# A change to a kernel

A Trainium2 kernel in raw Bass for eight cores. Each change is traced through the code before it is run; then its result is given, and at the end why.

## The inputs

The reference program's inputs, by name, type and shape, before any split over the cores:

~~~text
x: float32 [64, 64, 64, 32]
L0_conv_w1r: float32 [32, 32, 16, 16, 16]
L0_conv_w1i: float32 [32, 32, 16, 16, 16]
L0_conv_w2r: float32 [32, 32, 16, 16, 16]
L0_conv_w2i: float32 [32, 32, 16, 16, 16]
L0_conv_w3r: float32 [32, 32, 16, 16, 16]
L0_conv_w3i: float32 [32, 32, 16, 16, 16]
L0_conv_w4r: float32 [32, 32, 16, 16, 16]
L0_conv_w4i: float32 [32, 32, 16, 16, 16]
L1_conv_grid: float32 [12]
L1_conv_W: float32 [32, 8]
L2_conv_W: float32 [4, 3, 3, 32, 32]
L2_conv_b: float32 [4, 32]
L3_conv_W: float32 [32, 32, 32, 32]
~~~

## The kernel

This version passes the check below. Parts that the changes do not touch are left out, as marked.

~~~python
from contextlib import ExitStack
import concourse.bass as bass
from concourse import mybir
F32 = mybir.dt.float32
BF16 = mybir.dt.bfloat16
ALU = mybir.AluOpType
ACT = mybir.ActivationFunctionType
AX_X = mybir.AxisListType.X
D = H = W = 64
C = 32
G = 16
PAIR = 2
NP = D // PAIR
CORES = 8
OWN = D // CORES
OP = OWN // PAIR
PARTS = 2
PART_PAIRS = OP // PARTS
M = 16
KH = 2 * M
KHP = M + 1
KW = M
M3 = 32
KNOTS, BASES, ORDER = 12, 8, 3
# ... lines 25 to 35 left out
    def sb(self, name, shape, dt=F32):
        return self.ctx.enter_context(self.nc.sbuf_tensor(f"{self.tag}_{name}", shape, dt, side=self.side))
    def ps(self, name, cols=512):
        return self.ctx.enter_context(self.nc.psum_tensor(f"{self.tag}_{name}", [128, cols], F32))
    def sem(self, name):
        return self.ctx.enter_context(self.nc.semaphore(f"{self.tag}_{name}"))
# ... lines 42 to 102 left out
def row_variance_tensor(pe, st, i):
    pe.wait_ge(st.s_sq, i + 1)
    for d2 in range(PAIR):
        ins = pe.matmul(st.pv[:, d2 * 32:d2 * 32 + 32], st.var[:, d2, :],
# ... lines 107 to 113 left out
        self.bn = [pl.sb(f"bn{p}", [128, G, 6]) for p in range(2)]
        self.sums = pl.sb("sums", [128, 2, G])
        self.avg_in = pl.sem("avg_in")
        self.minus_mean = [pl.sb(f"minus_mean{p}", [128, G]) for p in range(2)]
        self.dev = pl.sb("dev", [128, G, 2])
        self.dev2 = pl.sb("dev2", [128, G, 2])
        self.sq2 = pl.sb("sq2", [128, G, 2])
        self.ve = pl.sb("ve", [128, 2, G])
        self.turned = [pl.sb(f"turned{p}", [128, PAIR * G]) for p in range(2)]
        self.root = [pl.sb(f"root{p}", [128, PAIR]) for p in range(4)]
        self.rstd = pl.sb("rstd", [128, PAIR, 2 * G])
        self.mhalf = pl.sb("mhalf", [128, PAIR])
        self.avg = pl.sb("avg", [128, 128])
        self.pmv = pl.ps("pmv")[:, 0:2 * G]
        self.s_bn, self.s_ms, self.s_pmv = pl.sem("s_bn"), pl.sem("s_ms"), pl.sem("s_pmv")
        self.s_mean, self.s_dev, self.s_dev2 = pl.sem("s_mean"), pl.sem("s_dev"), pl.sem("s_dev2")
        self.s_sq2, self.s_sq = pl.sem("s_sq2"), pl.sem("s_sq")
        self.s_ve, self.s_turn, self.s_root = pl.sem("s_ve"), pl.sem("s_turn"), pl.sem("s_root")
        self.s_rstd, self.s_mh = pl.sem("s_rstd"), pl.sem("s_mh")
class Layer0:
    QUARTER = NP // 4
# ... lines 135 to 146 stand in the diff
        self.w_in = [pl.sem(f"w_in{p}") for p in range(self.FIRST)]
        self.fd, self.ed = pl.sb("fd", [128, 128]), pl.sb("ed", [128, 2, 128])
        self.diag = pl.sb("diag", [128, 8])
        self.tables_in = pl.sem("tables_in")
        self.z_out = [pl.sem(f"z_out{p}") for p in range(self.ZBUFS)]
        self.read = 0
    def read_back(self, eng, spectra_dram, lo, hi, cut=0, cuts=1):
        for p in range(self.ZBUFS):
            eng.wait_ge(self.z_out[p], 64 * ((hi + self.ZBUFS - 1 - p) // self.ZBUFS))
        quarter, width = lo // self.QUARTER, KW * 1024 // cuts
# ... lines 157 to 174 stand in the diff
        turn, slot = divmod(half - self.FIRST, self.RING)
        return slot, (half - self.FIRST if turn == 0 else half - self.RING), turn + 2
    def weights_of(self, half):
        slot = self.place(half)[0]
        return self.once[slot - self.RING] if slot >= self.RING else self.w_buf[slot]
    def load_weights(self, eng, half):
        eng.dma_start(self.weights_of(half)[:, :], self.weights[half]).then_inc(self.w_in[self.place(half)[0]], 16)
    def load_piece(self, eng, half, piece):
        eng.dma_start(self.weights_of(half)[piece::self.PIECES], self.weights[half][piece::self.PIECES]
                      ).then_inc(self.w_in[self.place(half)[0]], 16)
    def loaded(self, half):
        slot, _, times = self.place(half)
        return self.w_in[slot], 16 * (self.PIECES + times - 1)
def phase_forward(nc, x, consts, spectra_dram, l0):
    with ExitStack() as ctx:
        pl = Places(nc, ctx, "A")
        BUFS = 5
        last, (once, turned) = l0.w_buf[l0.EARLY], l0.once
        X = [once[:, 0:ROW], once[:, ROW:2 * ROW], last[:, 0:ROW], last[:, ROW:2 * ROW], pl.sb("x4", [128, ROW])[:]]
# ... lines 194 to 200 stand in the diff
        P_z = [[pl.ps(f"pz{p}{half}") for half in range(2)] for p in range(2)]
        st = ForwardStats(pl)
        s_const = pl.sem("const")
        x_in = [pl.sem(f"x_in{p}") for p in range(BUFS)]
        z_out = l0.z_out
        s_xn = {"act": pl.sem("xn_act"), "pool": pl.sem("xn_pool")}
        s_h, s_rows, s_w, s_z = pl.sem("h"), pl.sem("rows"), pl.sem("w"), pl.sem("z")
        xv = x.rearrange("(n d) h w c -> n h d (w c)", d=PAIR)
        block = ctx.enter_context(nc.Block())
        STEPS = NP + 3
        BANKS = [(0, 6), (6, 11), (11, 16)]
        ON_ACT = 8
        PIECE_AT = {2 + 7 * i // 4: divmod(i, l0.PIECES) for i in range(l0.EARLY * l0.PIECES)}
        READ_AT = {hi + 4 + cut: (hi - l0.QUARTER, hi, cut) for hi in (8, 16, 24) for cut in range(4)}
        def store(eng, n, signs):
            p, (quarter, at) = n % ZBUFS, divmod(n, l0.QUARTER)
            eng.wait_ge(s_z, 2 * (n + 1))
# ... lines 218 to 227 stand in the diff
                sp.dma_start(X[s % BUFS], xv[s]).then_inc(x_in[s % BUFS], 16)
            load(0)
            sp.dma_start(st.avg[:], consts["avg"]).then_inc(st.avg_in, 16)
            load(1)
            for dst, name in ((fh, "fh0"), (fw, "fw0")):
                sp.dma_start(dst[:], consts[name]).then_inc(s_const, 16)
            load(2)
            for s in range(STEPS):
                if s + 3 < NP:
                    if s + 3 >= BUFS:
                        for e in s_xn.values():
                            sp.wait_ge(e, s + 3 - BUFS + 1)
                    load(s + 3)
                if s == 4:
                    for dst, name in ((l0.fd, "fd0"), (l0.ed, "ed0"), (l0.diag, "diag8")):
                        sp.dma_start(dst[:], consts[name]).then_inc(l0.tables_in, 16)
                if NP - 2 <= s <= NP:
                    for e in s_xn.values():
# ... lines 246 to 273 stand in the diff
                lo, hi = BANKS[b]
                act.wait_ge(s_h, len(BANKS) * n + b + 1)
                if b == 0 and n >= 2:
                    act.wait_ge(s_w, n - 1)
                act.activation(rows[n % 2][:, lo:hi].rearrange("p g r n -> p (g r n)"),
                               P_h[b][:, 0:(hi - lo) * 2 * PAIR * KHP], ACT.Copy).then_inc(s_rows, 1)
            for s in range(NP + 1):
                if s >= 1:
                    keep_rows(s - 1, 0)
                if s < NP:
                    act.wait_ge(st.s_mean, s + 1)
                    if s >= 2:
                        act.wait_ge(s_h, len(BANKS) * (s - 1))
                    for g in range(ON_ACT):
                        ins = act.activation(XN[s % 2][:, g * 128:g * 128 + 128].rearrange("p (c w) -> p c w", c=2),
                                             X[s % BUFS].rearrange("p (w g c) -> p g c w", g=G, c=2)[:, g],
                                             ACT.Identity, bias=st.minus_mean[s % 2][:, g:g + 1])
                    ins.then_inc(s_xn["act"], 1)
# ... lines 292 to 298 stand in the diff
                pool.wait_ge(st.s_turn, n + 1)
                if n >= 4:
                    pool.wait_ge(st.s_rstd, PAIR * (n - 3))
                pool.tensor_tensor(st.root[n % 4][:], st.turned[n % 2][:, 0:PAIR], st.mhalf[:], ALU.pow).then_inc(st.s_root, 1)
            pool.memset(st.mhalf[:], -0.5).then_inc(st.s_mh, 1)
            pool.wait_ge(st.s_mh, 1)
            for n in range(NP):
                pool.wait_ge(st.s_mean, n + 1)
                if n >= 2:
                    pool.wait_ge(s_h, len(BANKS) * (n - 1))
                pool.tensor_tensor(XN[n % 2][:, ON_ACT * 128:].rearrange("p (g c w) -> p g c w", c=2, w=W),
                                   X[n % BUFS].rearrange("p (w g c) -> p g c w", g=G, c=2)[:, ON_ACT:],
                                   st.minus_mean[n % 2][:, ON_ACT:].unsqueeze(2).unsqueeze(3)
                                   .broadcast_to([128, G - ON_ACT, 2, W]), ALU.add).then_inc(s_xn["pool"], 1)
                if n >= 1:
                    root(n - 1)
            root(NP - 1)
        @block.vector
        def _(dve):
            def spectra(m):
                p = m % ZBUFS
                dve.wait_ge(st.s_root, m + 1)
                if m >= 1:
                    dve.wait_ge(s_z, 2 * m)
                for d2 in range(PAIR):
                    dve.transpose(st.rstd[:, d2], st.root[m % 4][:, d2:d2 + 1].broadcast_to([128, 2 * G])
# ... lines 325 to 334 stand in the diff
            for s in range(STEPS):
                k, m = s - 1, s - 3
                if s < NP:
                    dve.wait_ge(x_in[s % BUFS], 16 * (s // BUFS + 1))
                    xg = X[s % BUFS].rearrange("p (w g c) -> p g w c", g=G, c=2)
                    for g in range(G):
                        ins = dve.bn_stats(st.bn[s % 2][:, g, :], xg[:, g])
                    ins.then_inc(st.s_bn, 1)
                    dve.wait_ge(st.s_bn, s + 1)
                    dve.tensor_tensor(st.sums[:, 0], st.bn[s % 2][:, :, 1], st.bn[s % 2][:, :, 4], ALU.add).then_inc(st.s_ms, 1)
                if m >= 0:
                    spectra(m)
                if s <= NP:
                    dve.wait_ge(st.s_pmv, s + 1)
                if s < NP:
                    dve.tensor_tensor(st.dev[:, :, :], st.bn[s % 2][:, :, 1::3], st.pmv[:, 0:G].unsqueeze(2).broadcast_to([128, G, 2]),
                                      ALU.subtract).then_inc(st.s_dev, 1)
                if 0 <= k < NP:
                    if k >= 1:
                        dve.wait_ge(st.s_turn, k)
                    dve.tensor_scalar(st.ve[:], st.pmv[:, G:2 * G].unsqueeze(1).broadcast_to([128, 2, G]), 1.0 / W, EPS,
                                      ALU.mult, ALU.add).then_inc(st.s_ve, 1)
                if s < NP:
# ... lines 358 to 360 left out
                if 0 <= k < NP:
# ... lines 362 to 365 left out
                if s < NP:
                    dve.wait_ge(st.s_dev2, s + 1)
                    dve.tensor_tensor(st.sq2[:, :, :], st.dev2[:, :, :], st.bn[s % 2][:, :, 2::3], ALU.add).then_inc(st.s_sq2, 1)
                    if s >= 2:
                        for e in s_xn.values():
# ... lines 371 to 375 left out
        def _(pe):
            pe.wait_ge(st.avg_in, 16)
            def averages(s):
                lo, hi = (0 if s < NP else G), (2 * G if s >= 1 else G)
                if s < NP:
# ... lines 381 to 387 left out
                pe.matmul(st.pmv[:, lo:hi], st.avg[:, :], st.sums[:].rearrange("p a g -> p (a g)")[:, lo:hi],
                          start=True, stop=True).then_inc(st.s_pmv, 1)
            def over_h(n, b):
                if b == 0:
                    pe.wait_ge(s_xn["act"], n + 1)
                    pe.wait_ge(s_xn["pool"], n + 1)
                if n >= 1:
                    pe.wait_ge(s_rows, len(BANKS) * (n - 1) + b + 1)
                lo, hi = BANKS[b]
                width = 2 * PAIR * KHP
                for g in range(lo, hi):
                    ins = pe.matmul(P_h[b][:, (g - lo) * width:(g - lo + 1) * width], XN[n % 2][:, g * 128:g * 128 + 128],
                                    fh[:, :], start=True, stop=True)
                ins.then_inc(s_h, 1)
            def over_w(n):
                pe.wait_ge(s_rows, len(BANKS) * (n + 1))
                if n >= 2:
                    pe.wait_ge(s_z, 2 * (n - 1))
                for half in range(2):
                    for ri in range(2):
                        ins = pe.matmul(P_z[n % 2][half][:, 0:8 * PAIR * KHP], fw[:, ri, :],
                                        rows[n % 2][:, half * 8:half * 8 + 8, ri], start=(ri == 0), stop=(ri == 1))
                ins.then_inc(s_w, 1)
            for s in range(NP + 2):
                if s <= NP:
                    averages(s)
                if s == 1:
                    pe.wait_ge(s_const, 32)
                if 1 <= s <= NP:
                    over_h(s - 1, 0)
                if s >= 2:
                    over_w(s - 2)
# ... lines 420 to 430 stand in the diff
        R = [pl.sb(f"r{p}", [128, 4, 2, C]) for p in range(2)]
        Y = [(pl, Places(nc, ctx, "B", side="right"))[p].sb(f"y{p}", [128, 2, 4, 4, C]) for p in range(2)]
        P_d = pl.ps("pd", 2 * 512)
        P_m = [pl.ps(f"pm{p}", 2 * 512) for p in range(2)]
        P_y = [pl.ps(f"py{p}") for p in range(2)]
        s_zero = [pl.sem(f"zero{p}") for p in range(2)]
        s_turned, s_f, s_mm, s_cross = pl.sem("turned"), pl.sem("f"), pl.sem("mm"), pl.sem("cross")
        s_r, s_b, s_y = pl.sem("r"), pl.sem("b"), pl.sem("y")
# ... lines 439 to 445 stand in the diff
            eng.wait_ge(s_y, 8 * g + 8)
            for kg in groups:
                eng.dma_start(dst[g, kg], Y[g % 2][kg * 32:kg * 32 + 2 * OWN].rearrange("p h k w o -> p h k (w o)")
                              ).then_inc(y_out[g % 2], 16)
        def operands(eng, copy, share, kw):
            eng.wait_ge(s_f, kw + 1)
            if kw < 2:
                eng.wait_ge(s_zero[kw], 1)
            else:
                eng.wait_ge(s_mm, 4 * (kw - 1))
            for k4 in (share, 2 + share):
                for rq in range(4):
                    role, q = divmod(rq, 2)
                    to = (2 * q + role) * 32
                    copy(SZ[kw % 2][to:to + 32, k4, :, :, q, :], banks[k4 * 32:k4 * 32 + 32, :, rq]
# ... lines 461 to 470 stand in the diff
                sp.wait_ge(s_mm, before + 1)
                l0.load_weights(sp, u)
                if u == l0.FIRST + 2 * l0.RING:
                    keep.spread_taps(sp)
                if before > l0.RING:
                    for to, src, sem in others[0:4]:
                        sp.dma_start(to, src).then_inc(sem, 16)
                    others = others[4:]
            store_images(sp, TILES // 8 - 1, range(2, 4))
# ... lines 480 to 492 stand in the diff
        @block.scalar
        def _(act):
            def copy(dst, src):
                return act.activation(dst, src, ACT.Copy)
            def keep_rows(t):
                kw, hh = divmod(t, 2)
                g, p = kw // 4, kw // 4 % 2
                act.wait_ge(s_b, t + 1)
                if g >= 2 and t % 8 == 0:
                    act.wait_ge(y_out[p], 64)
# ... lines 503 to 510 stand in the diff
                    operands(act, copy, 0, t // 2 + 1)
                if t >= 1:
                    keep_rows(t - 1)
            keep_rows(TILES - 1)
            for p in range(2):
                act.wait_ge(y_out[p], 128)
        @block.vector
        def _(dve):
            def sums(t, half):
                u = 2 * t + half
                dve.wait_ge(s_mm, u + 1)
                if u >= 1:
                    dve.wait_ge(s_r, u)
                dve.tensor_tensor(cross[:], P_m[half][:, :].rearrange("p (n b) -> p n b", b=8),
                                  l0.diag[:].unsqueeze(1).broadcast_to([128, 128, 8]), ALU.mult).then_inc(s_cross, 1)
                dve.wait_ge(s_cross, u + 1)
                if t >= 2:
                    dve.wait_ge(s_b, t - 1)
# ... lines 529 to 537 stand in the diff
                sums(t, 0)
                if t % 2 == 0 and t // 2 + 1 < KW:
                    operands(dve, lambda d, s: dve.tensor_copy(d, s), 1, t // 2 + 1)
                sums(t, 1)
                keep.make(dve, t)
# ... lines 543 to 549 stand in the diff
                for kg in range(KH // 4):
                    ins = pe.matmul(P_d[:, kg * 128:kg * 128 + 128],
                                    T[:, 4 * kg:4 * kg + 4].rearrange("p h c -> p (h c)"), l0.fd[:, :],
                                    start=True, stop=True)
                ins.then_inc(s_f, 1)
            def products(t, half):
                u = 2 * t + half
                kw, hh = divmod(t, 2)
                if hh == 0:
                    for e in range(2):
                        pe.wait_ge(s_keep[e], 8 * kw + 4 * (half + 1))
                pe.wait_ge(*l0.loaded(u))
                if u >= 2:
                    pe.wait_ge(s_cross, u - 1)
                w = l0.weights_of(u)[:].rearrange("p (k g s f) -> p k g s f", k=2, g=4, s=2)
                for k2 in range(2):
                    for s in range(2):
                        at = k2 * 512 + s * 256
                        for kg in range(4):
                            ins = pe.matmul(P_m[half][kg * 32:kg * 32 + 32, at:at + 256],
                                            SZ[kw % 2][:, 2 * half + k2, hh * 4 + kg, 2 * s:2 * s + 2]
                                            .rearrange("p r q b -> p (r q b)"), w[:, k2, kg, s],
# ... lines 572 to 582 left out
            for t in range(TILES):
                products(t, 0)
                if t % 2 == 0 and t // 2 + 1 < KW:
# ... lines 586 to 590 left out
class LayerConstants:
    KG = KNOTS // 4
    def __init__(self, nc, ctx, while_made, consts, params):
        pl, tmp = Places(nc, ctx, "K", side="right"), Places(nc, while_made, "M", side="right")
# ... lines 595 to 622 left out
    def loads(self):
# ... lines 624 to 630 left out
        for dst, name in ((self.gh, "gh0"), (self.gw, "gw0"), (self.fh, "fh3"), (self.fw, "fw3"), (self.ident, "ident"),
                          (self.gavg, "gavg"), (self.gsum, "gsum"), (self.avg, "avg"), (self.var, "var"), (self.dc, "dc3")):
            jobs.append((dst[:], self.consts[name], self.s_const))
# ... lines 634 to 679 left out
    def conv_bias(self, dve):
        self.own_channel(dve, self.bias)
        pairs = self.BT[:].rearrange("q (g e) -> q g e", e=2)
        self.link(dve, dve.tensor_reduce(self.both[:], pairs, AX_X, ALU.add))
        self.link(dve, dve.scalar_tensor_tensor(pairs, self.both[:].unsqueeze(2).broadcast_to([128, G, 2]), -0.5, pairs,
                                                ALU.mult, ALU.add))
        self.own_channel(dve, self.apart)
    def knot_products(self, dve):
# ... lines 688 to 690 left out
        def gap(a, b):
            lo = KNOTS * a + b
            return flat[:, lo:lo + (KNOTS + 1) * (BASES - 1) + 1:KNOTS + 1]
# ... lines 694 to 729 left out
def phase_images(nc, x, keep, conv3_w, images_dram, spectra3_dram, mixed_dram, out):
    with ExitStack() as ctx:
        pl = Places(nc, ctx, "C")
        KG = keep.KG
        gh, gw, fh, fw, ident, gavg, gsum = keep.gh, keep.gw, keep.fh, keep.fw, keep.ident, keep.gavg, keep.gsum
        SG, WC, CA, CB, apart = keep.SG, keep.WC, keep.CA, keep.CB, keep.apart
        low, high, shut, dc = keep.low, keep.high, keep.shut, keep.dc
        mid, f0, slope0 = keep.gk[:, MID:MID + 1], keep.f0, keep.slope0
# ... lines 738 to 747 left out
        Z = [pl.sb(f"z{p}", [128, G, PAIR * M3]) for p in range(2)]
# ... lines 749 to 752 left out
        st = RowStats(pl, P_s, keep.avg, keep.var)
# ... lines 754 to 771 left out
        z_out = [pl.sem(f"z_out{p}") for p in range(2)]
# ... lines 773 to 780 left out
        first_in, first_pool = [[pl.sem(f"{name}{b}") for b in range(4)] for name in ("first_in", "first_pool")]
# ... lines 782 to 790 left out
        TURNS, GROUPS = M3 // 4, M3 // 8
# ... lines 792 to 811 left out
        def first(i):
            return i == 0
        def last(i):
# ... lines 815 to 819 left out
        for i in range(OP):
            if not end(i):
                TAKEN.append(("back0", i + 2, 2))
            if not first(i):
# ... lines 824 to 826 left out
            if last(i):
                TAKEN.append(("mix3", 0, 2))
            if not first(i):
                TAKEN.append(("spectra3", i - 1, 2))
        TAKEN += [("mix3", 2, 2), ("rows3", OP - 1, 4), ("spectra3", OP - 1, 2)]
        TURN_OF = {(what, i): sum(t[2] for t in TAKEN[:at]) for at, (what, i, _) in enumerate(TAKEN)}
# ... lines 833 to 855 left out
        def copied(eng, i, b):
            if i == 0:
                eng.wait_ge(first_in[b], 16 * (11 if b == 0 else ON_SP))
# ... lines 859 to 862 left out
        def copies(eng, i, lo, hi, at, cols, sem):
            for k, w4 in [divmod(n, 4) for n in range(lo, hi)]:
                eng.dma_start(TT[k * C:k * C + C, w4, at:at + cols], XT[i % 3][w4 * C:w4 * C + C, at:at + cols]
                              ).then_inc(sem, 16)
        def load_images(eng, i, images):
            for d2 in images:
                eng.dma_start(IM[i % 2][d2 * 64:d2 * 64 + 64], images_dram[i * PAIR + d2].rearrange("r k f -> (r k) f")
                              ).then_inc(im_in[i % 2], 16)
        def store_z(eng, i, p, channels):
# ... lines 872 to 874 left out
            for c2 in channels:
                for ri in range(2):
                    lo = c2 * 64 + ri * 32
                    at = i % PART_PAIRS * PAIR * M3
                    eng.dma_start(spectra3_dram[i // PART_PAIRS, :, :, c2, ri, at:at + PAIR * M3],
                                  Z[p][lo:lo + 32]).then_inc(z_out[p], 16)
        def load_spectra3(eng, e, u, turns, bands):
            for p in range(2):
                eng.wait_ge(z_out[p], 64 * (e + 1))
# ... lines 884 to 896 left out
        def load_mixed(eng, i, images):
            eng.wait_ge(mixed_out[i // PART_PAIRS], 16 * 4)
            at = i % PART_PAIRS * PAIR
            for d2 in images:
                for ri in range(2):
                    eng.dma_start(IM3[i][d2 * 64 + ri * 32:d2 * 64 + ri * 32 + 32].rearrange("p (k n) -> p k n", k=4),
                                  mixed_dram[i // PART_PAIRS, :, :, ri, at + d2]).then_inc(im3_in[i], 16)
        def rows3_part(i, b2, d2):
            return AI3[i % 2][:, 8 * b2:8 * b2 + 8].rearrange("q g (h d) -> q (g h) d", d=PAIR)[:, :, d2]
# ... lines 906 to 917 left out
        def _(sp):
# ... lines 919 to 936 left out
            for b in range(4):
                copies(sp, 0, 0, 6 if b == 0 else ON_SP, b * 512, 512, first_in[b])
# ... lines 939 to 947 left out
            for d2 in range(PAIR):
                sp.wait_ge(s_y, 4 * OP)
                sp.dma_start(gh[d2 * 64:d2 * 64 + 64], keep.consts["gh3"]).then_inc(table3_in, 16)
            sp.dma_start(gw3[:], keep.consts["gw3"]).then_inc(table3_in, 16)
# ... lines 952 to 973 left out
        def _(pool):
            pool.memset(st.mhalf[:, :, :], -0.5).then_inc(st.s_mh, 1)
            pool.wait_ge(st.s_mh, 1)
            def channel_root(i):
                pool.wait_ge(s_ve1, i + 1)
                if not first(i):
# ... lines 980 to 999 left out
            for i in range(OP):
                if not last(i):
# ... lines 1002 to 1006 left out
                if not first(i):
# ... lines 1008 to 1010 left out
        def _(act):
            def rows_back(i):
                for l in range(2):
                    k, before, use = bank_of("back0", i, l)
                    act.wait_ge(ring, use)
                    if l == 0 and not first(i):
# ... lines 1017 to 1027 left out
            def rows3(i, parts):
                for l in parts:
                    k, before, use = bank_of("rows3", i, l)
                    act.wait_ge(ring, use)
                    if l == 0 and not first(i):
# ... lines 1033 to 1039 left out
            def square(i, n):
                if n >= 4 or not first(i):
# ... lines 1042 to 1057 left out
            def rows3_back(i):
                for b2 in range(2):
# ... lines 1060 to 1062 left out
                    for d2 in range(1 if i == PART_PAIRS else PAIR):
                        act.activation(rows3_part(i, b2, d2), H3[b2][d2][:, :], ACT.Copy).then_inc(s_ai3, 1)
# ... lines 1065 to 1069 left out
            copies(act, 0, 6, 11, 0, 512, first_in[0])
            turned(1, (0, 1, 2, 3))
            for i in range(OP):
                for n in range(TILES):
# ... lines 1074 to 1076 left out
                    if n in (5, 6, 7) and not first(i):
                        after_conv(i - 1, {5: (0,), 6: (1, 2), 7: (3,)}[n])
                    if n in (9, 10) and not first(i):
# ... lines 1080 to 1082 left out
                    if n == 11 and last(i):
# ... lines 1084 to 1101 left out
        def _(dve):
# ... lines 1103 to 1111 left out
            def normalise(i):
                xi = XT[i % 3].rearrange("q (w h d) -> q d w h", h=H, d=PAIR)
                for half in range(2):
# ... lines 1115 to 1117 left out
                    for d2 in range(PAIR):
                        ins = dve.bn_stats(bn1[:, d2, half * 6:half * 6 + 6], xi[:, d2, half * 8:half * 8 + 8])
# ... lines 1120 to 1140 left out
            def scale_in(i):
# ... lines 1142 to 1148 left out
                for d2 in range(PAIR):
                    dve.tensor_scalar(xi[:, d2], xi[:, d2], middle[:, d2:d2 + 1], rstd1[:, d2:d2 + 1],
# ... lines 1151 to 1153 left out
            def spectra(i):
                p = i % 2
                if later(i):
                    dve.wait_ge(z_out[p], 64 * (i // 2))
# ... lines 1158 to 1161 left out
                for l in range(2):
                    k, before, use = bank_of("spectra3", i, l)
                    dve.wait_ge(ring, use)
                    dve.tensor_tensor(Z[p][:, l * 8:l * 8 + 8].rearrange("q g (d h) -> q g d h", d=PAIR),
# ... lines 1166 to 1168 left out
            def clamp(i, n):
# ... lines 1170 to 1172 left out
                if n >= 3 or not first(i):
# ... lines 1174 to 1176 left out
            def add_spline(i, b):
# ... lines 1178 to 1184 left out
                for d2 in range(PAIR):
                    dve.scalar_tensor_tensor(ub[:, d2], ui[:, d2], slope[p][:, d2:d2 + 1], xi[:, d2], ALU.add,
                                             ALU.mult).then_inc(s_ub, 1)
                dve.wait_ge(s_sum, TILES * i + KG * b + KG)
                for d2 in range(PAIR):
                    dve.wait_ge(s_ub, 8 * i + 2 * b + d2 + 1)
                    dve.scalar_tensor_tensor(xi[:, d2], fi[:, d2], level[p][:, d2:d2 + 1], ub[:, d2], ALU.add, ALU.add,
                                             accum_out=sum2[:, b, d2:d2 + 1]).then_inc(s_x2, 1)
            def signs(i):
# ... lines 1194 to 1198 left out
                if not first(i):
                    dve.wait_ge(s_cv, 4 * i)
                for d2 in range(PAIR):
                    dve.tensor_scalar(SG[:, :, PAIR:PAIR + PAIR * H].rearrange("q w (h d) -> q d w h", d=PAIR)[:, d2],
                                      XT[i % 3].rearrange("q (w h d) -> q d w h", h=H, d=PAIR)[:, d2],
                                      bar[:, d2:d2 + 1], 0.5, ALU.is_ge, ALU.subtract).then_inc(s_sg, 1)
# ... lines 1205 to 1215 left out
            for i in range(OP):
                if not first(i):
                    add_spline(i - 1, 3)
                if not last(i):
                    normalise(i + 1)
                if not first(i):
                    signs(i - 1)
                if not last(i):
# ... lines 1224 to 1227 left out
                if not last(i):
# ... lines 1229 to 1231 left out
                if not last(i):
# ... lines 1233 to 1236 left out
                if not first(i):
# ... lines 1238 to 1244 left out
                if not first(i):
# ... lines 1246 to 1249 left out
                if not first(i):
                    row_stats_end(dve, st, i - 1, (i - 1) % 2)
                if not last(i):
                    for n in range(3):
                        clamp(i + 1, n)
                if not first(i):
                    spectra(i - 1)
# ... lines 1257 to 1261 left out
            spectra(OP - 1)
# ... lines 1263 to 1278 left out
        def _(pe):
            def back0(i):
# ... lines 1281 to 1285 left out
                for g in range(8):
                    for ri in range(2):
                        for d2 in range(PAIR):
                            rows = slice(d2 * 64, d2 * 64 + 64)
                            ins = pe.matmul(PB[d2][ri * 64:ri * 64 + 64, g * 64:g * 64 + 64], IM[i % 2][rows, g::8],
                                            gh[rows, ri * 64:ri * 64 + 64], start=True, stop=True,
                                            tile_position=(d2 * 64, ri * 64))
                            if g == 7 and ri == 1:
# ... lines 1294 to 1305 left out
            def turn(i, blocks):
                if blocks[0] == 0:
                    pe.wait_ge(s_x1, 4 * i + 4)
                for b in blocks:
# ... lines 1310 to 1312 left out
                    for n in range(4):
                        at = (4 * b + n) * 128
                        ins = pe.transpose(PB[k][:, n * 128:n * 128 + 128], X[i % 2][:, at:at + 128], ident[:, :])
                    ins.then_inc(ring, 1)
            def mean1_tensor(i):
                pe.wait_ge(s_ms1, i + 1)
                if not first(i):
# ... lines 1320 to 1324 left out
            def conv(i, b):
                if b == 0:
                    pe.wait_ge(s_sg, 2 * i + 2)
                lo, bank = b * 512, block_bank("x3", i, b)
                blocks = range(max(4 * b - 1, 0), min(4 * b + 5, 16))
                for blk in blocks:
                    c0 = max((4 * blk - 1) * C, lo)
                    c1 = min((4 * blk + 5) * C, lo + 512)
                    off = (4 * blk - 1) * C
                    for dh in range(3):
                        ins = pe.matmul(bank[:, c0 - lo:c1 - lo], SG[:, blk, PAIR * dh:PAIR * dh + 128],
# ... lines 1336 to 1338 left out
            def forward3(i, parts):
                if parts[0] == 0:
                    pe.wait_ge(s_x3, 4 * i + 4)
                for l in parts:
                    k, before, use = bank_of("rows3", i, l)
                    pe.wait_ge(free[k], before)
                    for n in range(8):
                        at = (8 * l + n) * W
                        for ri in range(2):
                            ins = pe.matmul(PB[k][ri * 64:ri * 64 + 64, n * 64:n * 64 + 64], X3[i][:, at:at + W],
                                            fh[:, ri * 64:ri * 64 + 64], start=True, stop=True, tile_position=(0, ri * 64))
# ... lines 1350 to 1363 left out
            def turn_back(i, b):
                pe.wait_ge(s_x2, 8 * i + 2 * b + 2)
                block_free(pe, "x3", i, b)
                for n in range(4):
                    at = (4 * b + n) * 128
                    ins = pe.matmul(block_bank("x3", i, b)[:, n * 128:n * 128 + 128], XT[i % 3][:, at:at + 128], ident[:, :],
                                    start=(n == 0), stop=False, is_transpose=True, skip_group_check=True)
                ins.then_inc(s_t, 1)
            def add_up(i, n):
                b, g = n // KG, n % KG
                squared(pe, i, n)
                if g == 0 and (n > 0 or not first(i)):
# ... lines 1376 to 1381 left out
                if g == 0 and (n > 0 or not first(i)):
# ... lines 1383 to 1390 left out
            def mix3(e, u):
# ... lines 1392 to 1400 left out
                for t in range(2):
                    for h in range(M3):
                        at, row = (t * TURNS + h // 4) * C, h % 4 * 32
                        ins = pe.matmul(bank[row:row + 32, at:at + C],
                                        XD[:, 2 * u + t].rearrange("q k n h -> q (k n) h")[:, :, h], WD[2 * u + t][:, h],
                                        start=True, stop=True, tile_position=(0, row))
                ins.then_inc(s_mix if e else ring, 1)
            def over_h3(i, b2):
# ... lines 1409 to 1419 left out
                for g in range(8):
                    for ri in range(2):
                        for d2 in range(PAIR):
                            rows, part = slice(d2 * 64, d2 * 64 + 64), slice(ri * 64, ri * 64 + 64)
                            ins = pe.matmul(H3[b2][d2][part, g * 64:g * 64 + 64], IM3[i][rows, 8 * b2 + g::16],
                                            gh[rows, part], start=True, stop=True, tile_position=(d2 * 64, ri * 64))
                            if g == 7 and ri == 1:
# ... lines 1427 to 1449 left out
            for i in range(OP):
                for n in range(TILES):
                    add_up(i, n)
                    if n == 0 and not first(i):
                        mean2_tensor(i - 1)
                    if n == 0 and not end(i) and not first(i):
                        back0(i + 2)
                    if n == 1 and not last(i):
                        mean1_tensor(i + 1)
                    if n == 1 and not first(i):
                        turn_back(i - 1, 1)
                        turn_back(i - 1, 2)
                    if n == 2 and not last(i):
                        variance1_tensor(i + 1)
                    if n == 2 and not first(i):
                        conv(i - 1, 0)
                    if n == 3 and not first(i):
                        conv(i - 1, 1)
                        conv(i - 1, 2)
                    if n == 4 and not first(i):
# ... lines 1470 to 1473 left out
                    if n in (6, 7) and not first(i):
                        forward3(i - 1, {6: (0, 1), 7: (2, 3)}[n])
                    if n == 8 and not first(i):
# ... lines 1477 to 1479 left out
                    if n in (8, 9) and last(i):
                        mix3(0, n - 8)
                    if n == 9 and not first(i):
                        row_variance_tensor(pe, st, i - 1)
                    if n == 10 and not first(i):
# ... lines 1485 to 1523 left out
def tables():
    import numpy as np
    kd = np.r_[0:M, -M:0]
    n = np.arange(D)
    full = 2 * D - 1
# ... lines 1529 to 1536 left out
    ch, sh = cis(np.arange(KHP), n, full)
    ck, sk = cis(np.r_[0:M, -1:-M - 1:-1], n, full)
    c, s = cis(kd, n, full)
    back = inverse_rows(c, s).reshape(2, 2, 2, M // 2, 2, D)
    depth_back = np.zeros((4, 2, 2, M // 2, 2, 4, 4, D))
    for kg in range(4):
        depth_back[kg, :, :, :, :, kg, :2] = back.transpose(0, 2, 3, 1, 4, 5)
    depth_back = depth_back.reshape(128, 2, 4, 2, 2, D).transpose(0, 1, 2, 3, 5, 4)
    out = {"fh0": forward_rows(ch, sh, sc), "gh0": np.tile(inverse_rows(ck, sk), (2, 1)), "ed0": depth_back}
    fre = np.concatenate([c.T, s.T])
    fim = np.concatenate([-s.T, c.T])
    roles = np.stack([np.stack([fre, fim], -1), np.stack([-fim, fre], -1)], 1)
    depth = roles.reshape(128, 2, 2, 2, 8, 2).transpose(0, 1, 3, 2, 5, 4).reshape(128, 128)
    quarter, at, part = np.meshgrid(np.arange(4), np.arange(D // 4), np.arange(2), indexing="ij")
    out["fd0"] = np.zeros((128, 128))
    out["fd0"][4 * (D // 4 * part + at) + quarter] = depth[part * D + quarter * (D // 4) + at]
    cw, sw = cis(np.arange(KW), n, full)
# ... lines 1554 to 1556 left out
    weight = np.where(np.arange(KW) == 0, 1.0, 2.0)[:, None] * sc
    out["gw0"] = np.concatenate([np.einsum("kw,oq->kowq", weight * t, np.eye(4)).reshape(64, 256) for t in (cw, -sw)])
    k3 = np.arange(M3)
    c3, s3 = cis(k3, n, H)
    out["fh3"] = forward_rows(c3, s3)
    out["gh3"] = inverse_rows(c3, s3)
    out["fw3"] = np.stack([np.stack([c3, -s3]), np.stack([s3, c3])]).transpose(0, 3, 1, 2).reshape(128, 64)
    weight = np.where(k3 == 0, 1.0, 2.0)[:, None] / (H * W)
    order = k3.reshape(M3 // 4, 4).T.reshape(-1)
    out["gw3"] = np.concatenate([np.einsum("kw,oq->kowq", (weight * t)[order], two).reshape(64, 128) for t in (c3, -s3)])
    image = np.kron(np.ones((64, 64)), np.eye(2))
    out["avg"] = image / 128
    out["var"] = np.stack([np.repeat((np.arange(128) % 2 == d)[:, None], 128, 1) / (H * W * 2.0)
                           for d in range(2)], 1)
    group = (np.arange(128) % 32) // 2
    same = (group[:, None] == group[None, :]).astype(float)
    out["gavg"] = same / 32
    out["gsum"] = same / (H * W * 2.0)
    out["ident"] = np.eye(128)
    out["dc3"] = np.zeros((128, 128))
    out["dc3"][:, 0::64] = -H * W / 128 * (H * W * 2.0)
    out["diag8"] = (np.arange(128)[:, None] % 8 == np.arange(8)[None, :]).astype(float)
    return {k: np.ascontiguousarray(v, dtype=np.float32) for k, v in out.items()}
# ... lines 1580 to 1586 stand in the diff
    params = (args["L1_conv_grid"], args["L1_conv_W"], args["L2_conv_W"], args["L2_conv_b"])
    with ExitStack() as kept:
        with ExitStack() as ctx:
            with ExitStack() as once:
# ... lines 1591 to 1597 stand in the diff
    import numpy as np
    tiles = np.empty((KW, 2, 2, 2, 2, 2, 2, G // 2, 2, 4, 2, C, M // 2), np.float32)
    for n in range(4):
        dh, hh = divmod(n, 2)
        for role, part in enumerate("ri"):
            w = np.asarray(inputs[f"L0_conv_w{n + 1}{part}"])
            if hh == 1:
                w = w[:, :, :, ::-1]
            w = w.reshape(2, G // 2, 2, C, 2, M // 2, 4, 2, 2, KW)
            tiles[:, hh, :, :, role, :, :, :, :, :, dh] = w.transpose(9, 7, 4, 0, 2, 1, 8, 6, 3, 5)
    return tiles.reshape(4 * KW, 128, 4096)
def kernel(**inputs):
    import numpy as np
    import concourse.bacc as bacc
    from concourse.bass_utils import run_bass_kernel_spmd
    nc = bacc.Bacc("TRN2", target_bir_lowering=False, num_devices=1)
    arrays, args, consts = {}, {}, {}
    def shared(key, name, array):
        arrays[name] = array
        return nc.dram_tensor(name, array.shape, F32, kind="ExternalInput").ap()
    for key in _WHOLE:
# ... lines 1619 to 1631 left out
    for core in range(CORES):
# ... lines 1633 to 1637 left out
~~~

## The check

Each version is built for the chip and then run in the instruction-level simulator with its race detector on. The run must end, and the outputs must be finite and agree with the reference within bounds. A version can fail by a data race, a semaphore race, a deadlock, NaN or inf, wrong values, a read of memory that it has not written, or a refusal by the build. The simulator fills memory that was never written with NaN and refuses most reads of bytes that still belong to an earlier tile.

## Change 1, to the kernel above

~~~diff
--- before.py
+++ after.py
@@ -135,12 +135,12 @@
     RING, EARLY = 5, 4
     FIRST = RING + 2
     PIECES = 4
-    ZBUFS = 4
+    ZBUFS, MOVED = 4, 8
     def __init__(self, nc, ctx, once, weights):
         pl = Places(nc, ctx, "L0")
         self.weights = weights
         self.modes = pl.sb("modes", [128, KW * 1024])
-        self.modes_in, self.first_in, self.rest_in = pl.sem("modes_in"), pl.sem("first_in"), pl.sem("rest_in")
+        self.modes_in, self.moved = pl.sem("modes_in"), [pl.sem(f"moved{p}") for p in range(self.ZBUFS)]
         self.w_buf = [pl.sb(f"w{p}", [128, 4096]) for p in range(self.RING)]
         right = Places(nc, once, "L0", side="right")
         self.once = [right.sb(f"once{p}", [128, 4096]) for p in range(self.FIRST - self.RING)]
@@ -157,18 +157,19 @@
         rows = PAIR * (hi - lo)
         at, many = 0, 2 * rows
         eng.dma_start(self.modes[4 * at + quarter:4 * (at + many - 1) + quarter + 1:4, cut * width:(cut + 1) * width],
-                      spectra_dram[quarter].rearrange("r d h k f -> (r d) (h k f)")
+                      spectra_dram[quarter].rearrange("r d k s f -> (r d) (k s f)")
                       [at:at + many, cut * width:(cut + 1) * width]).then_inc(self.modes_in, 16)
         self.read += 1
-    def read_few(self, eng, spectra_dram, lo, hi, ri, first, last, sem):
+    def row_of(self, image, ri):
+        quarter, at = divmod(image, D // 4)
+        return 4 * (ri * D // 4 + at) + quarter
+    def all_in(self, eng):
+        eng.wait_ge(self.modes_in, 16 * self.read)
+        self.moved_in(eng, NP)
+    def moved_in(self, eng, pairs):
         for p in range(self.ZBUFS):
-            eng.wait_ge(self.z_out[p], 64 * ((hi + self.ZBUFS - 1 - p) // self.ZBUFS))
-        quarter, many = lo // self.QUARTER, PAIR * (hi - lo)
-        at = ri * D // 4 + PAIR * (lo % self.QUARTER)
-        start = 4 * at + quarter
-        dst = self.modes[start:start + 4 * (many - 1) + 1:4, :].rearrange("p (a f) -> p a f", a=4)
-        src = spectra_dram[quarter].rearrange("r d h k f -> (r d) (h k f)")[at:at + many].rearrange("p (a f) -> p a f", a=4)
-        eng.dma_start(dst[:, :, first * 256:last * 256], src[:, :, first * 256:last * 256]).then_inc(sem, 16)
+            ours = [n for n in range(NP - self.MOVED, pairs) if n % self.ZBUFS == p]
+            eng.wait_ge(self.moved[p], 16 * 8 * len(ours))
     def place(self, half):
         if half < self.FIRST:
             return half, None, 1
@@ -194,7 +195,7 @@
         XN = [turned[:, p * ROW:(p + 1) * ROW] for p in range(2)]
         rows = [pl.sb(f"rows{p}", [128, G, 2, PAIR * KHP]) for p in range(2)]
         ZBUFS = l0.ZBUFS
-        Z = [pl.sb(f"z{p}", [128, PAIR, 2, KHP, G // 2]) for p in range(ZBUFS)]
+        Z = [pl.sb(f"z{p}", [128, PAIR, KHP, 2, G // 2]) for p in range(ZBUFS)]
         fh = pl.sb("fh", [128, 2 * PAIR * KHP])
         fw = pl.sb("fw", [128, 2, 128])
         P_h = [pl.ps(f"ph{b}") for b in range(3)]
@@ -218,10 +219,20 @@
             for sign in signs:
                 for ri in range(2):
                     lo = sign * 64 + ri * 32
-                    dst = spectra_dram[quarter, ri, at * PAIR:(at + 1) * PAIR, :, :, sign * 128:sign * 128 + 128]
-                    eng.dma_start(dst.rearrange("d a k f -> k (d a) f"),
-                                  Z[p][lo:lo + 32, :, :, sign:sign + M].rearrange("k d a h g -> k (d a) (h g)")
+                    dst = spectra_dram[quarter, ri, at * PAIR:(at + 1) * PAIR, :, sign]
+                    eng.dma_start(dst.rearrange("d k f -> k d f"),
+                                  Z[p][lo:lo + 32, :, sign:sign + M].rearrange("k d h a g -> k d (h a g)")
                                   ).then_inc(z_out[p], 16)
+        def move(eng, n, sign):
+            eng.wait_ge(s_z, 2 * (n + 1))
+            for ri in range(2):
+                lo = sign * 64 + ri * 32
+                for d2 in range(PAIR):
+                    row = l0.row_of(n * PAIR + d2, ri)
+                    dst = l0.modes[row:row + 1, :].rearrange("o (k f) -> o k f", k=32)
+                    eng.dma_start(dst[:, :, sign * 256:sign * 256 + 256],
+                                  Z[n % ZBUFS][lo:lo + 32, d2, sign:sign + M].rearrange("k h a g -> k (h a g)")
+                                  ).then_inc(l0.moved[n % ZBUFS], 16)
         @block.sync
         def _(sp):
             def load(s):
@@ -246,28 +257,20 @@
                         sp.wait_ge(e, NP - 3)
                     for piece in ((0,), (1,), (2, 3))[s - NP + 2]:
                         l0.load_piece(sp, l0.EARLY, piece)
-                if s == NP + 1:
-                    for e in s_xn.values():
-                        sp.wait_ge(e, NP)
-                    l0.load_piece(sp, l0.RING, 0)
-                if s >= 3:
-                    store(sp, s - 3, (0, 1) if s - 3 < NP - 1 else (0,))
+                if 3 <= s < NP + 3 - l0.MOVED:
+                    store(sp, s - 3, (0, 1))
+                if s >= NP + 3 - l0.MOVED:
+                    for sign in (0, 1) if s - 3 < NP - 2 else (0,):
+                        move(sp, s - 3, sign)
                 if s in PIECE_AT:
                     l0.load_piece(sp, *PIECE_AT[s])
                 if s in READ_AT:
                     lo, hi, cut = READ_AT[s]
                     l0.read_back(sp, spectra_dram, lo, hi, cut, 4)
-                if s == NP:
-                    for ri in range(2):
-                        for k in (0, KW // 2):
-                            l0.read_few(sp, spectra_dram, NP - 8, NP - 4, ri, k, k + KW // 2, l0.modes_in)
-                            l0.read += 1
-                if s == NP + 1:
-                    for ri in range(2):
-                        for k in (0, KW // 2):
-                            l0.read_few(sp, spectra_dram, NP - 4, NP - 2, ri, k, k + KW // 2, l0.modes_in)
-                            l0.read += 1
-                    l0.load_piece(sp, l0.RING, 1)
+            for e in s_xn.values():
+                sp.wait_ge(e, NP)
+            for piece in range(l0.PIECES):
+                l0.load_piece(sp, l0.RING, piece)
         @block.scalar
         def _(act):
             def keep_rows(n, b):
@@ -292,7 +295,8 @@
                 if s >= 1:
                     keep_rows(s - 1, 1)
                     keep_rows(s - 1, 2)
-            store(act, NP - 1, (1,))
+            for n in (NP - 2, NP - 1):
+                move(act, n, 1)
         @block.gpsimd
         def _(pool):
             def root(n):
@@ -325,10 +329,14 @@
                                   ).then_inc(st.s_rstd, 1)
                 dve.wait_ge(st.s_rstd, PAIR * (m + 1))
                 dve.wait_ge(s_w, m + 1)
-                if m >= ZBUFS:
-                    dve.wait_ge(z_out[p], 64 * (m // ZBUFS))
+                stored = len([n for n in range(min(m, NP - l0.MOVED)) if n % ZBUFS == p])
+                if stored:
+                    dve.wait_ge(z_out[p], 64 * stored)
+                moved = len([n for n in range(NP - l0.MOVED, m) if n % ZBUFS == p])
+                if moved:
+                    dve.wait_ge(l0.moved[p], 16 * 8 * moved)
                 for half in range(2):
-                    dve.tensor_tensor(Z[p][:, :, half].rearrange("p d h g -> p g d h"),
+                    dve.tensor_tensor(Z[p][:, :, :, half].rearrange("p d h g -> p g d h"),
                                       P_z[m % 2][half][:, 0:8 * PAIR * KHP].rearrange("p (g d h) -> p g d h", g=8, d=PAIR),
                                       st.rstd[:, :, half * 8:half * 8 + 8].rearrange("p d g -> p g d").unsqueeze(3)
                                       .broadcast_to([128, 8, PAIR, KHP]), ALU.mult).then_inc(s_z, 1)
@@ -420,11 +428,10 @@
                 if 1 <= s <= NP:
                     over_h(s - 1, 1)
                     over_h(s - 1, 2)
-def phase_depth(nc, l0, keep, spectra_dram, images_dram):
+def phase_depth(nc, l0, keep, images_dram):
     with ExitStack() as ctx:
         pl = Places(nc, ctx, "B")
         TILES, HALVES = 2 * KW, 4 * KW
-        READS = l0.read
         T = pl.sb("t", [128, KH, C])
         SZ = [pl.sb(f"sz{p}", [128, 4, 8, 4, 2, 8]) for p in range(2)]
         cross = pl.sb("cross", [128, 128, 8])
@@ -439,7 +446,8 @@
         s_keep = [pl.sem(f"keep{e}") for e in range(2)]
         y_out = [pl.sem(f"y_out{p}") for p in range(2)]
         block = ctx.enter_context(nc.Block())
-        spectra = l0.modes[:].rearrange("p (a k h g) -> p k a h g", k=KW, a=4, g=8)
+        spectra = l0.modes[:].rearrange("p (c k h a g) -> p k c h a g", c=2, k=KW, a=2, g=8)
+        spread = T[:].rearrange("p h (a c g) -> p c h a g", a=2, c=2)
         banks = P_d[:].rearrange("p (kh rq n m) -> p kh rq n m", kh=8, rq=4, m=8)
         dst = images_dram.rearrange("d r (h g k) (w f) -> w g (d r) h k f", h=2, g=4, w=KW // 4)
         def store_images(eng, g, groups):
@@ -461,10 +469,8 @@
                          ).then_inc(s_keep[share], 1)
         @block.sync
         def _(sp):
-            l0.read_few(sp, spectra_dram, NP - 2, NP, 0, 0, 2, l0.first_in)
-            l0.read_few(sp, spectra_dram, NP - 2, NP, 0, 2, KW, l0.rest_in)
-            for half, piece in ((l0.RING, 2), (l0.RING, 3), *((l0.RING + 1, n) for n in range(l0.PIECES))):
-                l0.load_piece(sp, half, piece)
+            for piece in range(l0.PIECES):
+                l0.load_piece(sp, l0.RING + 1, piece)
             others = keep.loads()
             for u in range(l0.FIRST, HALVES):
                 before = l0.place(u)[1]
@@ -480,13 +486,11 @@
         @block.gpsimd
         def _(pool):
             pool.memset(SZ[1][:], 0.0).then_inc(s_zero[1], 1)
-            pool.wait_ge(l0.modes_in, 16 * READS)
-            pool.wait_ge(l0.first_in, 32)
+            l0.all_in(pool)
             for kw in range(1, KW):
-                if kw == 2:
-                    pool.wait_ge(l0.rest_in, 32)
                 pool.wait_ge(s_f, kw)
-                pool.tensor_copy(T[:].rearrange("p h (a g) -> p a h g", a=4), spectra[:, kw]).then_inc(s_turned, 1)
+                for c in range(2):
+                    pool.tensor_copy(spread[:, c], spectra[:, kw, c]).then_inc(s_turned, 1)
                 if kw == 4:
                     pool.wait_ge(s_mm, l0.FIRST)
                     keep.clear(pool)
@@ -503,8 +507,6 @@
                 copy(Y[p][:, hh, :, kw % 4], P_y[t % 2][:, 0:128].rearrange("p (k o) -> p k o", k=4)).then_inc(s_y, 1)
                 if t % 8 == 7:
                     store_images(act, t // 8, range(4) if t < TILES - 1 else range(2))
-            l0.read_few(act, spectra_dram, NP - 2, NP, 1, 0, 2, l0.first_in)
-            l0.read_few(act, spectra_dram, NP - 2, NP, 1, 2, KW, l0.rest_in)
             operands(act, copy, 0, 0)
             for t in range(TILES):
                 if t % 2 == 0 and t // 2 + 1 < KW:
@@ -529,9 +531,9 @@
                 dve.tensor_reduce(R[t % 2][:, 2 * half:2 * half + 2].rearrange("p k s o -> p (k s o)"), cross[:],
                                   AX_X, ALU.add).then_inc(s_r, 1)
             dve.memset(SZ[0][:], 0.0).then_inc(s_zero[0], 1)
-            dve.wait_ge(l0.modes_in, 16 * READS)
-            dve.wait_ge(l0.first_in, 32)
-            dve.tensor_copy(T[:].rearrange("p h (a g) -> p a h g", a=4), spectra[:, 0]).then_inc(s_turned, 1)
+            l0.all_in(dve)
+            for c in range(2):
+                dve.tensor_copy(spread[:, c], spectra[:, 0, c]).then_inc(s_turned, 1)
             dve.wait_ge(l0.tables_in, 48)
             operands(dve, lambda d, s: dve.tensor_copy(d, s), 1, 0)
             for t in range(TILES):
@@ -543,7 +545,7 @@
         @block.tensor
         def _(pe):
             def transform(kw):
-                pe.wait_ge(s_turned, kw + 1)
+                pe.wait_ge(s_turned, 2 * kw + 2)
                 if kw >= 1:
                     for e in range(2):
                         pe.wait_ge(s_keep[e], 8 * kw)
@@ -1580,7 +1582,7 @@
 def build(nc, args, consts, out):
     def scratch(name, shape):
         return nc.dram_tensor(name, shape, F32).ap()
-    spectra = scratch("spectra", [4, 2, D // 4, 2, 32, 256])
+    spectra = scratch("spectra", [4, 2, D // 4, 32, 2, 256])
     images = scratch("images", [OWN, 2, KH, KW * C])
     spectra3 = scratch("spectra3", [PARTS, M3, G, 2, 2, PART_PAIRS * PAIR * M3])
     mixed = scratch("mixed", [PARTS, M3, 4, 2, PART_PAIRS * PAIR, M3 // 4 * C])
@@ -1591,7 +1593,7 @@
                 l0 = Layer0(nc, ctx, once, args["L0_conv_w"])
                 phase_forward(nc, args["x"], consts, spectra, l0)
             keep = LayerConstants(nc, kept, ctx, consts, params)
-            phase_depth(nc, l0, keep, spectra, images)
+            phase_depth(nc, l0, keep, images)
         phase_images(nc, args["x_own"], keep, args["L3_conv_W"], images, spectra3, mixed, out)
 _WHOLE = ["x", "L1_conv_grid", "L1_conv_W", "L2_conv_W", "L2_conv_b"]
 def weight_tiles(inputs):
~~~

### Trace

1. Hunks in the diff's order.
- Layer0 names: `MOVED = 8`; semaphores `first_in` and `rest_in` go, four `moved{p}` come.
- `read_back` takes DRAM rows as `(k s f)`. `read_few` goes; `row_of`, `all_in` and `moved_in` come.
- `Z[p]` becomes [128, PAIR, KHP, 2, 8], the same size as before.
- `store` uses the new DRAM layout. `move` copies SBUF to SBUF, `Z` to `l0.modes`, incrementing `moved`.
- The sync loop stores pairs 0..23 and moves 24..31. The `read_few` calls at s = 32 and 33 go. Four pieces of half 5 are loaded after the loop.
- Activation moves pairs 30 and 31 with sign 1.
- Vector's waits before writing `Z` are recounted, and its output view follows the new layout.
- Phase B: new views `spectra` and `spread`. Two copies per kw go into `T`, `s_turned` counts 2 per kw, and its reads of the last two pairs go.
- `build`: `spectra` becomes [4, 2, 16, 32, 2, 256], and the argument is dropped.

2. Does the new row order give the same channels? A row is k 32, s 2, then (h 16, a 2, g 8), which is 32 * 512 = 16384 floats, equal to `KW * 1024`. The old view "(a k h g)" with a = 4 over rows [2, 32, 256] reads k 32 as (c 2, kw 16). The new view "(c k h a g)" infers h = 16384 / 512 = 32, which is sign 2 by 16. `spread` places it at channel (a c g), where the old a = 4 was (half, c). The orders agree.

3. Store shapes. `Z[p][lo:lo + 32, :, sign:sign + M]` is [32, 2, 16, 2, 8], and (h a g) is contiguous, giving [32, 2, 256]. The target, after "d k f -> k d f", is [32, 2, 256]. Closed.

4. Move addresses. For image 48 (pair 24, d2 0), `row_of(48, 0)` gives quarter 3, at 0, row 3. For image 63 with ri 1 it gives 4 * 31 + 3 = 127. `read_back` fills partitions 4j + quarter for quarters 0, 1 and 2 only, so moves and reads touch disjoint rows. The target is [1, 32, 256] inside one partition, and the source is [32, 256] over 32 partitions. Both name 8192 elements in the same order. The target keeps its partition in dim 0, as the Trainium skill's SBUF page asks. Whether the builder objects to the extra unit dim is not shown.

5. Counts. `store` gives 64 per pair, so each `z_out[p]` ends at 6 * 64 = 384. `read_back` with hi = 24 waits 64 * (27 // 4) = 384 for p 0 and 64 * (24 // 4) = 384 for p 3. It runs from s = 28, after store 23 at s = 26. It is called 12 times, so `modes_in` ends at 192 = 16 * `self.read`. Each moved pair gives 2 signs * 2 ri * 2 d2 = 8 DMAs, or 128. `moved[p]` ends at 256, and `all_in` waits for 256. Pairs 30 and 31 split sign 0 to sync and sign 1 to Activation, so none is lost or doubled.

6. Reuse of `Z` inside phase A. At m = 4, stored = 1 and the wait is 64. At m = 24, stored = 6 and moved = 0, so the wait is `z_out[0]` at 384. At m = 28, moved counts n = 24 and waits 128. At m = 31 it waits `moved[3]` at 128 for pair 27. Move 28 cannot raise `moved[0]` earlier, because it needs `s_z` 58, which comes after that write. No count can be met by a different pair. These waits cover pairs 24..27 and never the second moves of each slot.

7. Can sync or Activation block? Sync's last trip, s = 34, waits for `s_z` 64. Activation waits 62 and 64 after all its `keep_rows`. Vector reaches m = 31 at s = 34, needing move 27, issued at s = 30. No cycle appears.

8. Half 5 goes to `once[0]`, which holds X[0] and X[1], last used at pairs 30 and 31. `for e in s_xn.values(): sp.wait_ge(e, NP)` precedes all four pieces. `loaded(5)` wants 16 * (4 + 1 - 1) = 64, equal to four pieces. Half 6 over `XN` is still loaded in phase B. Closed.

9. `T` in phase B: Vector's two copies bring `s_turned` to 2, and `transform(0)` waits 2. Pool at kw = 1 waits `s_f` 1, then brings it to 4, which `transform(1)` awaits. Both engines call `all_in` before reading `modes`. Closed.

10. What did the removed block wait for? `read_few(..., NP - 4, NP - 2, ...)` at s = 33 made sync wait for `z_out[p]` with hi = 30: 64 * (33 // 4) = 512 for p 0 and 64 * (32 // 4) = 512 for p 1. So the stores of pairs 28 and 29, out of `Z[0]` and `Z[1]`, had landed before sync left phase A. Their successors are move 28 at s = 31 and move 29 at s = 32. In the new phase A nobody waits for `moved[0]` or `moved[1]` at 256. Does anything need that before phase B?

11. Phase B reuses the memory of phase A's `Places`. Offsets from the common left base, in bytes per partition:
- Phase A: `x4` 0-8192; `rows0` 8192-12544 (16*2*34*4 = 4352); `rows1` to 16896; `Z0` 16896-19072 (544*4 = 2176); `Z1` 19072-21248; `Z2` to 23424; `Z3` to 25600.
- Phase B: `T` 0-4096; `SZ[0]` 4096-12288; `SZ[1]` 12288-20480; `cross` 20480-24576; `R[0]` to 25600.

This assumes left tensors stack upwards in code order; the `right` ones lie apart. `SZ[1]` covers all of `Z0` and the first 1408 bytes of `Z1`.

12. First writers in phase B. Vector's memset of `SZ[0]` meets only `x4` and `rows0`, whose readers are engines. `T`, `cross` and `R` are written after `l0.all_in`. Pool begins with `pool.memset(SZ[1][:], 0.0).then_inc(s_zero[1], 1)` and only afterwards runs `l0.all_in(pool)`. The moves of pairs 28 and 29 read `Z0` and `Z1` without any completion wait before it. Leaving the first Block can gather the engines, but a DMA's landing is known only from its full semaphore count, as the Trainium skill's DMA page says. Issue on sync's queue, and the later issue of moves 30 and 31, prove nothing about moves 28 and 29. The memset is therefore unordered with DMA reads of the same bytes.

13. Does another chain cover it? `z_out[0]` stops at pair 20, before these moves. `s_z` shows that Vector wrote `Z`, not that the DMA read it. Activation waits for no `moved`. Nothing closes this question.

14. Ranking: the missing order on `Z0` and `Z1` holds on every schedule, and the detector should meet it at the start of phase B. Zeros in rows of quarter 3 would be its effect if the memset really arrived first. The unit dim of the move target is only a smaller build risk. Layouts, counts and weight pieces hold. The forecast is a data race between Pool's memset of `SZ[1]` and the moves of pairs 28 and 29.

Verdict before the run: it fails with a data race (chance of passing: 9 in 100).

### Result

The version failed with a data race.

~~~text
RaceCondition: Single-core race (core 0)
WRITE(B_sz1) without proper synchronization with prior op READ(A_z0) that updates L0_moved0 to 144, but this WRITE only waited on L0_moved0 >= 128. The prior op is SDMA packets on HWDGE queue of SP (qSPDynamicHW) engines 0,1,2,3,4,5,6,7,8,9,10,11,12,13,14,15 (#195 on engine 0).
Prior Instruction I-382 :  SP DMACopy wait:S[A_z]>=58 out=[dt.float32@L0_modes_set+573440:[[16384, 1], [512, 32], [1, 256]]] in=[dt.float32@A_z0_set:[[544, 32], [1, 1], [1, 256]]] queue=qSPDynamicHW mode=Copy oob_is_err=True cce_op=AluOpType.bypass single_packet=False ant_dge_precooked=False  update:S[L0_moved0]+=16
Current Instruction I-3789 :  PL Memset out=[dt.float32@B_sz1_set:[[2048, 128], [1, 2048]]] mode=Const constant=0  update:S[B_zero1]++1
~~~

## Trying a fix

Step 12 found this fault. `L0_moved0` at 144 is the first DMA of pair 28, `A_z` at 58 is that pair's gate, and 128 counts only pair 24. Pool needs 256 on `moved[0]` and `moved[1]` before `B_sz1`; a wait in front of its memset supplies exactly that.

~~~diff
--- before.py
+++ after.py
@@ -486,4 +486,5 @@
         @block.gpsimd
         def _(pool):
+            l0.moved_in(pool, NP - 2)
             pool.memset(SZ[1][:], 0.0).then_inc(s_zero[1], 1)
             l0.all_in(pool)
~~~

`moved_in` with 30 pairs waits for 256, 256, 128 and 128. The first two are full totals. Pairs 30 and 31 may raise the others early, but their `Z` writes follow Vector's waits for 128, so those increments are ordered. `SZ[1]` ends at byte 20480, below `Z2` at 21248, and `cross` and `R` follow `all_in`. The moves need nothing from phase B, so no deadlock arises. A hidden fault elsewhere is the main risk. Chance of passing: 88 in 100.

The patched version passed the check.

The run confirms that the added wait removes the race and that no second fault hid behind it in the simulator; the patched version was not run on a chip. It is a cure: Pool waits for the full counts of pairs 28 and 29 before its memset. It gives up the memset's overlap with those moves. Placing the memset after `l0.all_in(pool)` would also order it, but behind more DMAs.

## Why change 1 failed

The deciding rule is the one on the Trainium skill's DMA page: only the full semaphore count shows that a DMA has finished. Before the change, the `read_few` at `s == NP + 1` protected these lines: its waits for `z_out[0]` and `z_out[1]` at 512 held sync in phase A until the stores of pairs 28 and 29 had landed. A chip is exposed too: a late DMA would carry zeros into `modes` (not run).

The trace in hindsight. The forecast was right, and by the real cause. Step 10 decided it by asking what the removed `read_few` had waited for; steps 11 and 12 placed the reuse in bytes and found the memset ahead of `l0.all_in(pool)`.

Step 11 rested on an assumption about left-side stacking, and on a `ROW` whose definition is left out; the message confirms that `B_sz1` meets `A_z0`. The overlap with `Z[1]` is likely but unnamed; the patch waits for its move as well. The unit dim doubted in steps 4 and 14 is settled: the DMA was built, with `[[16384, 1], [512, 32], [1, 256]]`. The patched version's pass also clears the new layout, counts and weight pieces for the simulator.

To carry over. When a change removes a wait, or a call that contains one, list every semaphore count that it waited for. Then check that each DMA still reading a buffer is ordered before the next write over the same bytes, also where that write belongs to another tensor of a later phase.
